# A change to a kernel

A Trainium2 kernel in raw Bass. Each change is traced through the code before it is run; then its result is given, and at the end why.

## The inputs

From the reference program:

~~~python
kernel_name = 'mk_decoder_preln_d1_seqx_r4_7ee32b'
~~~

The reference program's inputs, by name, type and shape:

~~~text
x: float32 [8, 512, 256]
ctx_1024: float32 [8, 512, 256]
L0_attn_Wq: float32 [16, 256, 16]
L0_attn_bq: float32 [16, 16]
L0_attn_Wk: float32 [16, 256, 16]
L0_attn_bk: float32 [16, 16]
L0_attn_Wv: float32 [16, 256, 16]
L0_attn_bv: float32 [16, 16]
L0_attn_Wo: float32 [256, 256]
L0_attn_bo: float32 [256]
L0_xattn_Wq: float32 [256, 256]
L0_xattn_bq: float32 [256]
L0_xattn_Wk: float32 [256, 256]
L0_xattn_bk: float32 [256]
L0_xattn_Wv: float32 [256, 256]
L0_xattn_bv: float32 [256]
L0_ffn_ln1_scale: float32 [256]
L0_ffn_ln1_shift: float32 [256]
L0_ffn_wq: float32 [256, 256]
L0_ffn_wk: float32 [256, 256]
L0_ffn_wv: float32 [256, 256]
L0_ffn_wo: float32 [256, 256]
L0_ffn_bo: float32 [256]
L0_ffn_ln2_scale: float32 [256]
L0_ffn_ln2_shift: float32 [256]
L0_ffn_gate_w: float32 [256, 8]
L0_ffn_w1: float32 [8, 256, 512]
L0_ffn_w2: float32 [8, 256, 512]
L0_ffn_w3: float32 [8, 512, 256]
~~~

## The kernel

This version passes the check below. Parts that the changes do not touch are left out, as marked.

~~~python
from contextlib import ExitStack
import concourse.bass as bass
from concourse import mybir
ALU = mybir.AluOpType
ACT = mybir.ActivationFunctionType
AX_X = mybir.AxisListType.X
F32 = mybir.dt.float32
F32R = mybir.dt.float32r
BF16 = mybir.dt.bfloat16
I32 = mybir.dt.int32
U32 = mybir.dt.uint32
P = 128
NSEQ = 8
SEQ = 512
D = 256
KC = D // P
TT = SEQ // P
NT = NSEQ * TT
H = 16
DK = D // H
HG = 4
NG = H // HG
EPS = 1e-5
MASKED = -1e30
PAIR_OF_ONES = 1.0019378662109375
E_N = 8
HID = 512
HC = HID // P
MT = (2 * NSEQ * SEQ + E_N * (P - 1)) // P
REGION = NT * P + P
PAD_TILE = E_N * REGION
PLACE, WEIGHT = D, D + 1
ROW = D + 2
def wait(eng, sem, value):
    if not (isinstance(value, int) and value <= 0):
        eng.wait_ge(sem, value)
def wait_apart(eng, sem, value, passed):
    eng.wait_ge(sem, value)
    eng.sem_inc(passed, 1)
SPLIT = ((0, 0), (0, 1), (1, 0))
PRO, FIRST, MID, LAST, DRAIN = -1, 0, 1, NSEQ - 1, NSEQ
def each_body(eng, emit):
    for c in range(-1, NSEQ + 1):
        emit(c, {-1: PRO, 0: FIRST, NSEQ - 1: LAST, NSEQ: DRAIN}.get(c, MID), c % 2)
def runs(kind, off):
    at = {PRO: -1, FIRST: 0, MID: 1, LAST: NSEQ - 1, DRAIN: NSEQ}[kind] + off
    return 0 <= at < NSEQ
class Turns:
    def __init__(self, hooks):
        self.jobs = [(name, off, bank) for at in sorted(hooks) for name, off, bank in hooks[at] if bank is not None]
    def count(self, kind, bank, upto=None):
        n = 0
        for name, off, b in self.jobs:
            if name == upto:
                break
            n += b == bank and runs(kind, off)
        return n
    def before(self, c, kind, name):
        bank = next(b for n, _, b in self.jobs if n == name)
        local = self.count(kind, bank, name)
        pro = self.count(PRO, bank)
        if kind == PRO:
            return local
        if kind == FIRST:
            return pro + local
        first = pro + self.count(FIRST, bank)
        mid = self.count(MID, bank)
        if kind == DRAIN:
            return first + mid * (NSEQ - 2) + self.count(LAST, bank) + local
        return (c - 1) * mid + (first + local)
QROWS = (0, 0, 0, 1, 1, 2)
KROWS = (0, 1, 2, 0, 1, 0)
SROWS = len(QROWS) * DK
MROWS = SROWS + 2
ROW_UNITS = [(0, (0, 1, 2, 3)), (1, (0, 1)), (1, (2, 3))] + [(2, (h,)) for h in range(HG)] + [(3, (h,)) for h in range(HG)]
KEY_UNITS = [(0, (h,)) for h in range(HG)] + [(1, (h,)) for h in range(HG)] + [(2, (0, 1)), (2, (2, 3)), (3, (0, 1, 2, 3))]
NU = len(ROW_UNITS)
assert NU == len(KEY_UNITS)
KEY_DONE = [max(u for u, (kt, _) in enumerate(KEY_UNITS) if kt == t) + 1 for t in range(TT)]
ROW_BANKS = 3
PT_OFF = [HG * sum(SEQ - P * j for j in range(t)) for t in range(TT + 1)]
PV_AT = {1: 0, 4: 1, 7: 2, 9: 3}
VCOLS = 32
def row_before(u, g4):
    return g4 * NU + (u - ROW_BANKS + 1 if u >= ROW_BANKS else {0: 9, 1: 10, 2: 8}[u] + 1 - NU)
ATT_HOOKS = {
# ... lines 87 to 112 left out
ATT_TURNS = Turns(ATT_HOOKS)
PARTS = ("q0", "k0", "q1", "k1")
LAG_ACT, LAG_SPLIT, LAG_STORE = 0, 1, 4
def attention_phase(nc, consts, x_sb, k_rows, values, name, w, x_dram=None, y_sb=None, out_dram=None):
    first = x_dram is not None
    ident, ident_bf, neg_mask, minus_half, eps = (consts[n] for n in ("ident", "ident_bf", "neg_mask", "minus_half", "eps"))
    part_dram = nc.dram_tensor(f"{name}_parts", (2, 4, 3, P, SEQ), BF16).ap()
    max_dram = nc.dram_tensor(f"{name}_max", (NG, 2, HG * TT, P), BF16).ap()
    with ExitStack() as ctx:
        def sb(n, shape, dt=F32):
            return ctx.enter_context(nc.sbuf_tensor(f"{name}_{n}", shape, dt))
        sems = []
        def sem(n):
            sems.append(nc.alloc_semaphore(name=f"{name}_{n}"))
            return sems[-1]
        def pair(n, shape):
            return [sb(f"{n}_{part}", shape, F32R) for part in ("hi", "lo")]
# ... lines 130 to 136 left out
        stats, mv = sb("stats", [P, TT, 6]), sb("mv", [P, TT, 2])
# ... lines 138 to 153 left out
        row_ps = [ctx.enter_context(nc.psum_tensor(f"{name}_row{i}", [P, SEQ], F32)) for i in range(ROW_BANKS)]
        key_ps = [ctx.enter_context(nc.psum_tensor(f"{name}_key{i}", [P, SEQ], F32)) for i in range(2)]
        ctx_ps = ctx.enter_context(nc.psum_tensor(f"{name}_ctx", [P, SEQ], F32))
        misc_ps = [ctx.enter_context(nc.psum_tensor(f"{name}_misc{i}", [P, SEQ], F32)) for i in range(2)]
# ... lines 158 to 170 left out
        LN_ALL, POWS = (4, 1) if first else (4, 5)
        W_ALL, C_ALL = (16 * 6, 16 * 5) if first else (16 * 3, 16 * 4)
        MEMSETS = 2 if first else 1
        passed = consts["passed"]
        misc_full, misc_free = [sem(f"misc_full{i}") for i in range(2)], [sem(f"misc_free{i}") for i in range(2)]
# ... lines 176 to 178 left out
        BIAS_FULL, BIAS_DONE, FOLD_FULL = (0, 1, 2) if first else (1, 2, 3)
        stream_done, stream_out = (None, None) if first else (sem("stream_done"), sem("stream_out"))
        def slots(c, kind):
            for g in range(NG):
                row = (c, g) if runs(kind, 0) else None
                back2 = (c, g - 2) if g >= 2 else (c - 1, g + 2)
                key = back2 if runs(kind, 0 if g >= 2 else -1) else None
                back3 = (c, 0) if g == 3 else (c - 1, g + 1)
                pv = back3 if runs(kind, 0 if g == 3 else -1) else None
                yield g, row, key, pv
        def hooks(c, kind, g, step):
            for job, off, bank in ATT_HOOKS.get((g, step), []):
                if runs(kind, off):
                    turn = ATT_TURNS.before(c, kind, job) if bank is not None else None
                    yield job, c + off, bank, turn
        def late_hooks(c, kind, g, at, lag, flush=True):
            if lag <= at < NU:
                yield from hooks(c, kind, g, at - lag)
            if at == (NU - 1 if flush else NU):
                for step in range(NU - lag, NU):
                    yield from hooks(c, kind, g, step)
        def tiles(c):
            return bass.ds(c * TT, TT)
        def load_head_weights(eng, n):
            for kc in range(KC):
                eng.dma_start(w_loaded[n][:, kc, :].rearrange("p (h k) -> p h k", h=H),
                              w[("wq", "wk", "wv")[n]][:, kc * P:(kc + 1) * P, :].rearrange("h p k -> p h k")).then_inc(weights_in, 16)
        with nc.Block() as block:
            @block.sync
            def _(sp):
                def load_x(c, parity):
                    sp.dma_start(x_sb[:, tiles(c), :],
                                 x_dram[bass.ds(c, 1), :, :].rearrange("o (t p) d -> p (o t) d", p=P)).then_inc(x_in[parity], 16)
                def load_column(dst, src):
                    sp.dma_start(dst, src, allow_slow_non_contiguous=True).then_inc(consts_in, 16)
# ... lines 214 to 224 left out
                def store_parts(c, j, parity):
                    sp.wait_ge(low_done, c * 4 + (j + 1))
                    sp.dma_start(part_dram[parity, j].rearrange("s p t -> p s t"), parts[j][:]).then_inc(parts_out[parity][j // 2], 16)
                def load_rows(c, g, parity):
                    wait_apart(sp, parts_out[parity][g // 2], (c - parity) * 16 + 32, passed["sp"])
                    wait(sp, key_scores, ((c - 1) * NG + (g + 1)) * NU)
                    for rows, order, j0 in ((q_rows, QROWS, 0), (k_rows, KROWS, 1)):
                        src = part_dram[parity, j0 + g // 2 * 2]
                        for r, part in enumerate(order):
                            sp.dma_start(rows[g][r * DK:(r + 1) * DK, :, :],
                                         src[part, (g % 2) * 64:(g % 2) * 64 + 64, :].rearrange("(h d) t -> d h t", h=HG)
                                         ).then_inc(rows_in[g], 16)
                def body(c, kind, parity):
                    if first and kind in (PRO, FIRST):
                        for b in range(2, 4) if kind == PRO else range(4, NSEQ):
                            wait(sp, x_in[b % 2], b // 2 * 16)
                            load_x(b, b % 2)
                    for g, row, key, pv in slots(c, kind):
                        for step in range(NU):
                            for job, b, bank, turn in hooks(c, kind, g, step):
                                if job[:2] == "mt":
                                    mg = int(job[2])
                                    sp.wait_ge(misc_free[1], turn + 1)
                                    sp.dma_start(max_dram[mg].rearrange("s r t -> (s r) t"), max_rows[:]).then_inc(max_out[mg % 2], 16)
                                    sp.wait_ge(max_out[mg % 2], (b * 2 + (mg // 2 + 1)) * 16)
# ... lines 250 to 285 left out
                def key_unit(c, g, u):
                    kt, heads = KEY_UNITS[u]
                    n = SEQ - kt * P
                    out = key_ps[(u + g) % 2]
                    if u == 0:
                        pe.wait_ge(max_in[g], (c + 1) * 16)
                    wait(pe, exp_done, (c * NG + g) * NU + (u - 1))
                    for k, h in enumerate(heads):
                        mm = pe.matmul(out[:, k * n:(k + 1) * n], k_rows[g][0:MROWS, h, kt * P:(kt + 1) * P],
                                       q_rows[g][0:MROWS, h, kt * P:SEQ], start=True, stop=True, skip_group_check=True)
                    mm.then_inc(key_scores, 1)
                def pv(c, g, kt, parity):
                    if kt == 0:
                        wait(pe, ctx_out, c * NG + g)
                    pe.wait_ge(mask_done, (c * NG + g) * TT + (kt + 1))
                    p = probs[g % 2][:, PT_OFF[kt]:PT_OFF[kt + 1]].rearrange("p (h n) -> p h n", h=HG)
                    for h in range(HG):
                        mm = pe.matmul(ctx_ps[VCOLS * h:VCOLS * (h + 1), kt * P:SEQ], values[parity][:, kt, g * HG + h, :],
                                       p[:, h, :], start=(kt == 0), stop=(kt == TT - 1), skip_group_check=True)
                    if kt == TT - 1:
                        mm.then_inc(pv_done, 1)
                def transposes(out, pieces, sem_):
                    for k, piece in enumerate(pieces):
                        mm = pe.transpose(out[:, k * P:(k + 1) * P], piece, ident[:])
                    mm.then_inc(sem_, 1)
                def split_product(out, lhs, rhs, sem_=None):
                    for kc in range(KC):
                        for a, b in SPLIT:
                            mm = pe.matmul(out, lhs(kc, a), rhs(kc, b), start=(kc == 0 and a == b), stop=(kc == KC - 1 and a == 1),
                                           skip_group_check=True)
                    if sem_ is not None:
                        mm.then_inc(sem_, 1)
                def product(out, lhs, rhs, sem_=None):
                    for kc in range(KC):
                        mm = pe.matmul(out, lhs(kc), rhs(kc), start=(kc == 0), stop=(kc == KC - 1), skip_group_check=True)
                    if sem_ is not None:
                        mm.then_inc(sem_, 1)
# ... lines 323 to 384 left out
            def _(act):
# ... lines 386 to 401 left out
                def exp_unit(c, g, u):
                    kt, heads = KEY_UNITS[u]
                    n = SEQ - kt * P
                    if u == 0:
                        wait(act, pv_done, c * NG + (g - 1))
                    act.wait_ge(key_scores, (c * NG + g) * NU + (u + 1))
                    at = PT_OFF[kt] + heads[0] * n
                    act.activation(probs[g % 2][:, at:at + len(heads) * n], key_ps[(u + g) % 2][:, 0:len(heads) * n],
                                   ACT.Exp, scale=DK ** -0.5).then_inc(exp_done, 1)
                def body(c, kind, parity):
                    for g, row, key, pvg in slots(c, kind):
                        for step in range(NU):
                            if key:
                                exp_unit(*key, step)
                            for job, b, bank, turn in late_hooks(c, kind, g, step, LAG_ACT):
                                if bank is None or job[:2] in ("ut", "wo"):
                                    continue
                                k = int(job[2]) if len(job) == 3 else int(job[1])
                                act.wait_ge(misc_full[bank], turn + 1)
                                src, free = misc_ps[bank], misc_free[bank]
                                if job[:2] == "mt":
# ... lines 423 to 441 left out
            def _(dve):
# ... lines 443 to 449 left out
                def ln_stats(b, n, src):
                    base = b * LN_ALL + n * 4
                    for t in range(TT):
                        ins = dve.bn_stats(stats[:, t, :], src(t))
                    ins.then_inc(ln_steps, 1)
                    wait_apart(dve, ln_steps, base + 1, passed["dve"])
                    for t in range(TT):
                        ins = dve.bn_aggr(mv[:, t, :], stats[:, t, :])
                    ins.then_inc(ln_steps, 1)
                    dve.wait_ge(ln_steps, base + 2)
                    dve.tensor_scalar(var_eps[:], mv[:, :, 1], EPS, None, ALU.add).then_inc(ln_steps, 1)
                def ln_apply(b, n, src, dst):
                    dve.wait_ge(rstd_done, b * POWS + (n + 1))
                    for t in range(TT):
                        ins = dve.tensor_scalar(dst(t), src(t), mv[:, t, 0:1], rstd[:, t:t + 1], ALU.subtract, ALU.mult)
                    ins.then_inc(norm_done, 1)
                def split(b, bank, turn, j):
                    dve.wait_ge(part_high, b * 4 + (j + 1))
                    wait(dve, low_done, b * 4 + (j - 1))
                    dve.scalar_tensor_tensor(out=rest32[j % 2][:], in0=misc_ps[bank][:], scalar=bias[:, j % 2, j // 2:j // 2 + 1],
                                             in1=parts[j][:, 0, :], op0=ALU.add, op1=ALU.subtract).then_inc(misc_free[bank], 1)
                def max_to_parts(b, g):
                    g4 = b * NG + g
                    mflat = maxes[g % 2][:].rearrange("p h t -> p (h t)")
                    m = HG * TT
                    dve.wait_ge(row_max, (g4 + 1) * NU)
                    dve.tensor_copy(max_parts[:, 0:m], mflat).then_inc(max_steps, 1)
                    dve.wait_ge(max_steps, g4 * 2 + 1)
                    dve.tensor_tensor(max_parts[:, m:2 * m], mflat, max_parts[:, 0:m], ALU.subtract).then_inc(max_steps, 1)
                def body(c, kind, parity):
                    for g, row, key, pvg in slots(c, kind):
# ... lines 481 to 499 left out
                        for step in range(NU):
# ... lines 501 to 507 left out
                            for job, b, bank, turn in late_hooks(c, kind, g, step, LAG_SPLIT):
                                if job in PARTS:
                                    split(b, bank, turn, PARTS.index(job))
                                elif job[:2] == "ht":
                                    k = int(job[2])
                                    dve.wait_ge(ht_high, b * 2 + (k + 1))
                                    dve.tensor_tensor(ht[1][:, k, :], misc_ps[bank][:], ht[0][:, k, :], ALU.subtract).then_inc(misc_free[bank], 1)
                            for job, b, bank, turn in hooks(c, kind, g, step):
                                xt = (lambda t: x_sb[:, b * TT + t, :])
# ... lines 517 to 527 left out
                                elif job[:2] == "ut":
                                    k = int(job[2])
                                    dve.wait_ge(misc_full[bank], turn + 1)
                                    src = misc_ps[bank][:].rearrange("p (t h n) -> p t h n", t=TT, h=HG)
                                    dve.reciprocal(sums[:], src[:, :, :, DK]).then_inc(sums_done, 1)
                                    dve.wait_ge(sums_done, b * NG + (k + 1))
                                    dve.tensor_tensor(
                                        ctx_tok[:, :, k * HG * DK:(k + 1) * HG * DK].rearrange("p t (h n) -> p t h n", h=HG),
                                        src[:, :, :, 0:DK], sums[:].unsqueeze(3).to_broadcast([P, TT, HG, DK]),
                                        ALU.mult).then_inc(misc_free[bank], 1)
                                elif job in ("wo0", "wo1"):
                                    k = int(job[2])
                                    dve.wait_ge(misc_full[bank], turn + 1)
                                    dve.wait_ge(resid_done, b + 1)
                                    xs = x_sb[:, bass.ds(b * TT + 2 * k, 2), :]
                                    src = misc_ps[bank][:].rearrange("p (t n) -> p t n", t=2)
                                    if first:
                                        dve.tensor_tensor(xs, src, xs, ALU.add).then_inc(misc_free[bank], 1)
                                    else:
                                        ys = y_sb[:, bass.ds(b * TT + 2 * k, 2), :]
                                        dve.tensor_tensor(ys, src, ys, ALU.add).then_inc(misc_free[bank], 1)
                                        dve.wait_ge(misc_free[bank], turn + 1)
                                        dve.tensor_tensor(xs, ys, xs, ALU.add).then_inc(stream_done, 1)
                each_body(dve, body)
            @block.gpsimd
            def _(pool):
# ... lines 554 to 557 left out
                def body(c, kind, parity):
                    for g, row, key, pvg in slots(c, kind):
                        for step in range(NU):
                            if key:
                                kc_, kg = key
                                for kt in range(TT):
                                    if step == KEY_DONE[kt] - 1:
                                        wait_apart(pool, exp_done, (kc_ * NG + kg) * NU + KEY_DONE[kt], passed["pool"])
                                        p = probs[kg % 2][:, PT_OFF[kt]:PT_OFF[kt + 1]].rearrange("p (h n) -> p h n", h=HG)[:, :, 0:P]
                                        pool.affine_select(out=p, in_=p, compare_op=ALU.is_ge, fill=0.0, base=0,
# ... lines 568 to 598 left out
                            for job, b, bank, turn in late_hooks(c, kind, g, step, LAG_SPLIT):
                                if job in PARTS:
                                    j = PARTS.index(job)
                                    wait_apart(pool, misc_free[bank], turn + 1, passed["pool"])
                                    pool.tensor_copy(parts[j][:, 1, :], rest32[j % 2][:]).then_inc(mid_done, 1)
                                    pool.wait_ge(mid_done, b * 4 + (j + 1))
# ... lines 605 to 607 left out
def make_constants(nc, ctx):
    ident = ctx.enter_context(nc.sbuf_tensor("ident", [P, P], F32))
    ident_bf = ctx.enter_context(nc.sbuf_tensor("ident_bf", [P, P], BF16))
    neg_mask = ctx.enter_context(nc.sbuf_tensor("neg_mask", [P, P], BF16))
    minus_half = ctx.enter_context(nc.sbuf_tensor("minus_half", [P, 1], F32))
    eps = ctx.enter_context(nc.sbuf_tensor("eps", [P, 1], F32))
    filled = ctx.enter_context(nc.semaphore("filled"))
    passed = {e: ctx.enter_context(nc.semaphore(f"passed_{e}")) for e in ("sp", "dve", "pool", "act")}
    with nc.Block() as block:
        @block.gpsimd
        def _(pool):
            pool.memset(minus_half[:], -0.5)
            pool.memset(eps[:], EPS)
            pool.memset(ident[:], 0.0)
            pool.memset(ident_bf[:], 0.0)
            pool.memset(neg_mask[:], 0.0).then_inc(filled, 1)
            pool.wait_ge(filled, 1)
            for t in (ident, ident_bf):
                pool.affine_select(out=t[:], in_=t[:], compare_op=ALU.not_equal, fill=1.0, base=0,
                                   pattern=[[-1, P]], channel_multiplier=1)
            pool.affine_select(out=neg_mask[:], in_=neg_mask[:], compare_op=ALU.is_ge, fill=MASKED, base=0,
                               pattern=[[-1, P]], channel_multiplier=1).then_inc(filled, 1)
    neg_mask = neg_mask[:].unsqueeze(1).to_broadcast([P, HG, P])
    return dict(ident=ident, ident_bf=ident_bf, neg_mask=neg_mask, minus_half=minus_half, eps=eps, passed=passed)
CROSS_HOOKS = {
    (0, 0): [("stats", 1, None), ("ct0", 1, 0)],
    (0, 1): [("ct1", 1, 1)],
    (1, 0): [("norm", 1, None)],
    (1, 1): [("k0", 1, 0)],
    (1, 2): [("k1", 1, 1)],
    (2, 0): [("ht0", 1, 0)],
    (2, 1): [("ht1", 1, 1)],
    (2, 2): [("v0", 1, 0)],
    (3, 0): [("q0", 1, 0)],
    (3, 1): [("q1", 1, 1)],
    (3, 2): [("v1", 1, 1)],
}
CROSS_TURNS = Turns(CROSS_HOOKS)
CROSS_STEPS = 3
def cross_phase(nc, consts, x_sb, y_sb, w, ctx_dram, past_sems, w_hidden, split_dram):
    ident, minus_half = consts["ident"], consts["minus_half"]
    with ExitStack() as ctx:
        def sb(n, shape, dt=F32):
            return ctx.enter_context(nc.sbuf_tensor(f"cross_{n}", shape, dt))
        def psum(n):
            return [ctx.enter_context(nc.psum_tensor(f"cross_{n}{i}", [P, SEQ], F32)) for i in range(2)]
        def sem(n):
            return ctx.enter_context(nc.semaphore(f"cross_{n}"))
        def pair(n, shape):
            return [sb(f"{n}_{part}", shape, F32R) for part in ("hi", "lo")]
        w_rows = [sb(f"{n}_rows", [P, KC, D]) for n in ("wq", "wk", "wv")]
        w_turned = [pair(f"{n}_turned", [P, KC, D]) for n in ("wq", "wk", "wv")]
        bq, bk, bv_row = sb("bq", [P, KC]), sb("bk", [P, KC]), sb("bv_row", [P, D])
        stats, mv = sb("stats", [P, TT, 6]), sb("mv", [P, TT, 2])
# ... lines 662 to 666 left out
        k_t = [pair(f"k_t{i}", [P, KC, SEQ]) for i in range(2)]
        values = [pair(f"values{i}", [P, TT, D]) for i in range(2)]
        row_max, minus_max = sb("row_max", [P, 2]), sb("minus_max", [P, 2])
        sums, inv_sums = sb("sums", [P, TT]), sb("inv_sums", [P, TT])
        probs = [sb(f"probs{i}", [P, SEQ]) for i in range(2)]
        probs_t = [pair(f"probs_t{i}", [P, TT, P]) for i in range(2)]
        score_ps, turn_ps, out_ps, misc_ps = psum("score"), psum("turn"), psum("out"), psum("misc")
        weights_in, w_full, w_high, w_ready = sem("weights_in"), sem("w_full"), sem("w_high"), sem("w_ready")
        turn_high, misc_high, bias_added = sem("turn_high"), [sem(f"misc_high{i}") for i in range(2)], sem("bias_added")
        ctx_loaded = [sem(f"ctx_loaded{i}") for i in range(2)]
        ln_steps, rstd_done = sem("ln_steps"), sem("rstd_done")
        scores_done, max_done, minus_done, exp_done = sem("scores_done"), sem("max_done"), sem("minus_done"), sem("exp_done")
        turn_full, turn_free, out_full, inv_done, out_free = (sem(n) for n in ("turn_full", "turn_free", "out_full", "inv_done", "out_free"))
        misc_full, misc_free = [sem(f"misc_full{i}") for i in range(2)], [sem(f"misc_free{i}") for i in range(2)]
        passed = consts["passed"]["dve"]
        W_ALL = 6 * 16
        spare = y_sb[:].rearrange("p t d -> p (t d)")
        whole = [spare[:, i * HID:(i + 1) * HID] for i in range(2)]
        halves = [[spare[:, (2 + 2 * i + k) * HID:(3 + 2 * i + k) * HID].bitcast(F32R) for k in range(2)] for i in range(2)]
        whole_in, halves_out = [sem(f"whole_in{i}") for i in range(2)], [sem(f"halves_out{i}") for i in range(2)]
        whole_high, whole_low = sem("whole_high"), sem("whole_low")
        CHUNKS = 2 * E_N * KC
        assert CHUNKS == NSEQ * TT
        def slots(c, kind):
            for qt in range(TT):
                score = (c, qt) if runs(kind, 0) else None
                turn = ((c, qt - 1) if qt >= 1 else (c - 1, TT - 1)) if runs(kind, 0 if qt >= 1 else -1) else None
                out = ((c, qt - 2) if qt >= 2 else (c - 1, qt + 2)) if runs(kind, 0 if qt >= 2 else -1) else None
                yield qt, score, turn, out
        def hooks(c, kind, g, step):
            for job, off, bank in CROSS_HOOKS.get((g, step), []):
                if runs(kind, off):
                    turn = CROSS_TURNS.before(c, kind, job) if bank is not None else None
                    yield job, c + off, bank, turn
        with nc.Block() as block:
            @block.sync
            def _(sp):
# ... lines 704 to 711 left out
                def load_whole(n):
                    wait(sp, whole_low, n - 1)
                    sp.dma_start(whole[n % 2], w_hidden[n // KC % 2][n // (2 * KC), n % KC * P:(n % KC + 1) * P, :]).then_inc(whole_in[n % 2], 16)
                def store_halves(n):
                    sp.wait_ge(whole_low, n + 1)
                    for k in range(2):
                        sp.dma_start(split_dram[n // (2 * KC), :, k, n // KC % 2, n % KC, :], halves[n % 2][k].bitcast(F32)).then_inc(halves_out[n % 2], 16)
                load_whole(0)
                load_whole(1)
                for c in range(-1, NSEQ):
                    for qt in range(TT):
                        n = c * TT + qt
                        if n >= 0:
                            store_halves(n)
                            if n + 2 < CHUNKS:
                                load_whole(n + 2)
                        if qt == 0 and c + 3 < NSEQ:
                            sp.wait_ge(misc_free[1], CROSS_TURNS.before(c, {-1: PRO, 0: FIRST}.get(c, MID), "ct1") + 1)
                            sp.dma_start(ctx_in_sb[(c + 3) % 2][:], ctx_dram[c + 3].rearrange("(t p) d -> p t d", p=P)).then_inc(ctx_loaded[(c + 3) % 2], 16)
                for i in range(2):
                    sp.wait_ge(halves_out[i], CHUNKS * 16)
            @block.tensor
            def _(pe):
                pe.wait_ge(weights_in, W_ALL)
# ... lines 736 to 741 left out
                pe.wait_ge(w_ready, 3)
                def product(out, n, lhs, rhs, sem_=None):
                    for kc in range(n):
                        for a, b in SPLIT:
                            mm = pe.matmul(out, lhs(kc, a), rhs(kc, b), start=(kc == 0 and a == b), stop=(kc == n - 1 and a == 1),
                                           skip_group_check=True)
                    if sem_ is not None:
                        mm.then_inc(sem_, 1)
                def body(c, kind, parity):
                    for qt, score, turn_, out_ in slots(c, kind):
                        for step in range(CROSS_STEPS):
                            if step == 0 and score:
                                n = c * TT + qt
                                wait(pe, exp_done, n - 1)
                                product(score_ps[qt % 2][:], KC, lambda kc, i: q_t[parity][i][:, kc, qt * P:(qt + 1) * P],
                                        lambda kc, i: k_t[parity][i][:, kc, :], scores_done)
                            if step == 1 and turn_:
                                tc, tq = turn_
                                n = tc * TT + tq
                                pe.wait_ge(exp_done, n + 1)
                                wait(pe, turn_free, n - 1)
                                for kt in range(TT):
                                    mm = pe.transpose(turn_ps[tq % 2][:, kt * P:(kt + 1) * P], probs[tq % 2][:, kt * P:(kt + 1) * P], ident[:])
                                mm.then_inc(turn_full, 1)
                            if step == 2 and out_:
                                oc, oq = out_
                                n = oc * TT + oq
                                op = parity if qt >= 2 else 1 - parity
                                pe.wait_ge(turn_free, n + 1)
                                wait(pe, out_free, n - 1)
                                product(out_ps[oq % 2][:, 0:D], TT, lambda kt, i: probs_t[oq % 2][i][:, kt, :], lambda kt, i: values[op][i][:, kt, :],
                                        out_full)
                            for job, b, bank, turn in hooks(c, kind, qt, step):
                                if bank is None:
                                    continue
                                out, full = misc_ps[bank], misc_full[bank]
                                wait(pe, misc_free[bank], turn)
                                k = int(job[-1])
                                if job[:2] == "ct":
# ... lines 781 to 786 left out
                                    pe.wait_ge(ln_steps, (b + 1) * 4)
                                    for t in range(TT):
                                        mm = pe.transpose(out[:, t * P:(t + 1) * P], hn[:, t, k * P:(k + 1) * P], ident[:])
                                    mm.then_inc(full, 1)
                                elif job[0] in "qk":
                                    if k == 0:
                                        pe.wait_ge(misc_free[1], CROSS_TURNS.before(c, kind, job[0] + "1"))
                                    src, wt = (ht, w_turned[0]) if job[0] == "q" else (ctx_t, w_turned[1])
                                    product(out[:], KC, lambda kc, i: wt[i][:, kc, k * P:(k + 1) * P], lambda kc, i: src[i][:, kc, :], full)
                                else:
                                    for t in range(2):
                                        product(out[:, t * D:(t + 1) * D], KC, lambda kc, i: ctx_t[i][:, kc, (2 * k + t) * P:(2 * k + t + 1) * P],
                                                lambda kc, i: w_turned[2][i][:, kc, :], full if t == 1 else None)
                each_body(pe, body)
            @block.scalar
            def _(act):
# ... lines 803 to 806 left out
                def body(c, kind, parity):
                    for qt, score, turn_, out_ in slots(c, kind):
                        for step in range(CROSS_STEPS):
# ... lines 810 to 814 left out
                            if step == 1 and turn_:
                                tc, tq = turn_
                                act.wait_ge(turn_full, tc * TT + tq + 1)
                                act.activation(probs_t[tq % 2][0][:].rearrange("p t n -> p (t n)"), turn_ps[tq % 2][:], ACT.Copy).then_inc(turn_high, 1)
                            for job, b, bank, turn in hooks(c, kind, qt, step):
                                if bank is None:
                                    continue
                                k = int(job[-1])
                                act.wait_ge(misc_full[bank], turn + 1)
                                src, high = misc_ps[bank], misc_high[bank]
                                if job[:2] in ("ct", "ht"):
# ... lines 826 to 832 left out
                        if score:
                            n = c * TT + qt
                            act.wait_ge(whole_in[n % 2], (n // 2 + 1) * 16)
                            wait(act, halves_out[n % 2], n // 2 * 32)
                            act.activation(halves[n % 2][0], whole[n % 2], ACT.Copy).then_inc(whole_high, 1)
                each_body(act, body)
            @block.vector
            def _(dve):
                def low(out, src, high):
                    return dve.tensor_tensor(out, src, high, ALU.subtract)
# ... lines 843 to 846 left out
                def body(c, kind, parity):
                    for qt, score, turn_, out_ in slots(c, kind):
                        for step in range(CROSS_STEPS):
                            if step == 0 and score:
                                n = c * TT + qt
                                dve.wait_ge(scores_done, n + 1)
                                dve.tensor_reduce(row_max[:, qt % 2:qt % 2 + 1], score_ps[qt % 2][:], AX_X, ALU.max).then_inc(max_done, 1)
                                dve.wait_ge(max_done, n + 1)
                                dve.tensor_scalar(minus_max[:, qt % 2:qt % 2 + 1], row_max[:, qt % 2:qt % 2 + 1], -1.0, None, ALU.mult).then_inc(minus_done, 1)
                            if step == 1 and turn_:
                                tc, tq = turn_
                                dve.wait_ge(turn_high, tc * TT + tq + 1)
                                hi, lo = (part[:].rearrange("p t n -> p (t n)") for part in probs_t[tq % 2])
                                low(lo, turn_ps[tq % 2][:], hi).then_inc(turn_free, 1)
                            if step == 2 and out_:
                                oc, oq = out_
                                n = oc * TT + oq
                                dve.wait_ge(bias_added, oc + 1)
                                dve.wait_ge(exp_done, n + 1)
                                dve.reciprocal(inv_sums[:, oq:oq + 1], sums[:, oq:oq + 1]).then_inc(inv_done, 1)
                                dve.wait_ge(inv_done, n + 1)
                                dve.wait_ge(out_full, n + 1)
                                xs = x_sb[:, oc * TT + oq, :]
                                dve.scalar_tensor_tensor(out=xs, in0=out_ps[oq % 2][:, 0:D], scalar=inv_sums[:, oq:oq + 1], in1=xs,
                                                         op0=ALU.mult, op1=ALU.add).then_inc(out_free, 1)
                            for job, b, bank, turn in hooks(c, kind, qt, step):
                                xt = (lambda t: x_sb[:, b * TT + t, :])
                                if job == "stats":
                                    for t in range(TT):
                                        ins = dve.bn_stats(stats[:, t, :], xt(t))
# ... lines 877 to 888 left out
                                else:
                                    k = int(job[-1])
                                    dve.wait_ge(misc_high[bank], turn + 1)
                                    src = misc_ps[bank]
                                    if job[:2] in ("ct", "ht"):
# ... lines 894 to 898 left out
                                    else:
                                        dst, bias = (q_t, bq) if job[0] == "q" else (k_t, bk)
                                        hi, lo = (part[:, k, :] for part in dst[1 - parity])
                                        ins = dve.scalar_tensor_tensor(out=lo, in0=src[:], scalar=bias[:, k:k + 1], in1=hi, op0=ALU.add,
                                                                       op1=ALU.subtract)
                                    ins.then_inc(misc_free[bank], 1)
                each_body(dve, body)
            @block.gpsimd
            def _(pool):
                nc.clear_and_free_semaphores(past_sems)
                pool.wait_ge(weights_in, W_ALL)
                def body(c, kind, parity):
                    if runs(kind, 1):
# ... lines 912 to 915 left out
                        xs = x_sb[:, bass.ds(b * TT, TT), :]
                        pool.tensor_tensor(xs, xs, bv_row[:].unsqueeze(1).to_broadcast([P, TT, D]), ALU.add).then_inc(bias_added, 1)
                    if runs(kind, 0):
                        for qt in range(TT):
# ... lines 920 to 924 left out
    def __init__(self, tensor):
        self.flat, self.at = tensor[:].rearrange("p t d -> p (t d)"), 0
    def take(self, a, b):
        self.at += a * b
        assert self.at <= NT * D
        return self.flat[:, self.at - a * b:self.at].rearrange("p (a b) -> p a b", a=a)
def routing_phase(nc, ctx, consts, x_sb, y_sb, w, sorted_dram, result_dram, weights, split_dram):
    ident, minus_half = consts["ident"], consts["minus_half"]
    def keep(n, shape, dt=F32):
        return ctx.enter_context(nc.sbuf_tensor(f"moe_{n}", shape, dt))
    tile_expert, tile_row = keep("tile_expert", [1, MT + 1], I32), keep("tile_row", [1, MT + 1], I32)
    ln_scale, ln_shift = keep("ln_scale", [P, KC]), keep("ln_shift", [P, KC])
    with ExitStack() as inner:
        def sb(n, shape, dt=F32):
            return inner.enter_context(nc.sbuf_tensor(f"route_{n}", shape, dt))
        def sem(n):
            return inner.enter_context(nc.semaphore(f"route_{n}"))
        def psum(n):
            return inner.enter_context(nc.psum_tensor(f"route_{n}", [P, SEQ], F32))
        gate = sb("gate", [P, KC, E_N])
        stats, mv = sb("stats", [P, TT, 6]), sb("mv", [P, TT, 2])
# ... lines 946 to 964 left out
        turn_ps = [[psum(f"turn{i}{k}") for k in range(2)] for i in range(2)]
# ... lines 966 to 976 left out
        MADE_ALL = 5
        STEPS = 9
        with nc.Block() as block:
# ... lines 980 to 997 left out
            def _(pool):
# ... lines 999 to 1025 left out
                for i in range(2):
                    pool.wait_ge(scattered[i], NSEQ // 2 * 2 * TT * 16)
            @block.tensor
            def _(pe):
# ... lines 1030 to 1060 left out
                def body(c, kind, parity):
                    if runs(kind, 0):
                        act.wait_ge(diff_done, c + 1)
                        act.activation(ratio[:], diff[:], ACT.Exp).then_inc(ratio_done, 1)
                    if runs(kind, 1):
                        b, i = c + 1, 1 - parity
                        act.wait_ge(turned, b + 1)
                        for kc in range(KC):
                            ins = act.activation(ht[i][:, kc, :], turn_ps[i][kc][:], ACT.Identity, scale=ln_scale[:, kc:kc + 1],
                                                 bias=ln_shift[:, kc:kc + 1])
                        ins.then_inc(ht_done, 1)
                        act.activation(rows[i][1][:, :, 0:D], rows[i][0][:, :, 0:D], ACT.Copy).then_inc(copied, 1)
# ... lines 1073 to 1096 left out
                        def done(ins, apart=False):
                            nonlocal step
                            step += 1
                            ins.then_inc(steps, 1)
                            if apart:
                                wait_apart(dve, steps, c * STEPS + step, passed)
                            else:
                                dve.wait_ge(steps, c * STEPS + step)
# ... lines 1105 to 1147 left out
                def done(ins):
                    nonlocal step
                    step += 1
                    ins.then_inc(steps, 1)
                    dve.wait_ge(steps, step)
# ... lines 1153 to 1172 left out
def expert_phase(nc, consts, x_sb, weights, tile_expert, tile_row, ln_scale, ln_shift, sorted_dram, result_dram, out_dram):
# ... lines 1174 to 1176 left out
    with ExitStack() as ctx:
        def sb(n, shape, dt=F32):
            return [ctx.enter_context(nc.sbuf_tensor(f"expert_{n}{i}", shape, dt)) for i in range(2)]
        spare = Spare(x_sb)
        def two(a, b):
            return [spare.take(a, b) for i in range(2)]
        def psum(n, count):
            return [ctx.enter_context(nc.psum_tensor(f"expert_{n}{i}", [P, HID], F32)) for i in range(count)]
        def sem(n):
            return ctx.enter_context(nc.semaphore(f"expert_{n}"))
# ... lines 1187 to 1191 left out
        turn_ps, a_ps, b_ps, ht_ps, out_ps = psum("turn", 1), psum("a", 2), psum("b", 2), psum("ht", 1), psum("out", 2)
# ... lines 1193 to 1200 left out
        def copy_out(eng, half):
            eng.wait_ge(stored[0], (MT // 2 + 1) * 16)
            eng.wait_ge(stored[1], MT // 2 * 16)
            for c in range(half * NSEQ // 2, (half + 1) * NSEQ // 2):
                eng.dma_start(out_dram[c], result_dram[c * SEQ:(c + 1) * SEQ, :]).then_inc(copied_out[half], 16)
            eng.wait_ge(copied_out[half], NSEQ // 2 * 16)
        def each_step(eng, emit):
            for j in range(-2, 2):
                emit(j, j % 2)
            with eng.Fori(0, MT // 2 - 2) as i:
                for k in range(2):
                    emit(i * 2 + (k + 2), k)
            for j in range(MT - 3, MT):
                emit(j, j % 2)
        def parts(j):
            static = isinstance(j, int)
            return (j + 2 if not static or j < MT - 2 else None,
                    j + 1 if not static or -1 <= j < MT - 1 else None,
                    j if not static or j >= 0 else None)
# ... lines 1220 to 1223 left out
                def row(j):
                    return sp.value_load(tile_row[0:1, bass.ds(j, 1)], min_val=0, max_val=PAD_TILE)
                def load(j, k):
                    sp.dma_start(rows[k], sorted_dram[bass.ds(row(j), P), 0:D]).then_inc(rows_in[k], 16)
                def load_meta(j, k):
                    wait(sp, stored[k], (j - k) * 8)
                    sp.dma_start(meta[k][:], sorted_dram[bass.ds(row(j), P), D:ROW]).then_inc(meta_in[k], 16)
                def tile(j, k):
                    if not isinstance(j, int) or j + 2 <= MT - 1:
                        sp.wait_ge(turned, j + 1)
                        load(j + 2, k)
                    load_meta(j, k)
# ... lines 1236 to 1247 left out
                def scatter(j, k):
                    pool.wait_ge(result_done, j + 1)
                    wait(pool, stored[1 - k], (j - k) * 8 + (16 if k else 0))
                    wait_apart(pool, meta_in[k], (j - k) * 8 + 16, passed)
                    pool.indirect_dma_start(out=result_dram, out_offset=bass.IndirectOffsetOnAxis(ap=meta[k][:, 0:1].bitcast(U32), axis=0),
                                            in_=result[k], in_offset=None, compute_op=ALU.add).then_inc(stored[k], 16)
# ... lines 1254 to 1264 left out
                def expert(j):
                    return pe.value_load(tile_expert[0:1, bass.ds(j, 1)], min_val=0, max_val=E_N - 1)
# ... lines 1267 to 1335 left out
def decoder_layer(nc, a, out_dram):
    with ExitStack() as ctx:
        x_sb = ctx.enter_context(nc.sbuf_tensor("x_sb", [P, NT, D], F32))
        y_sb = ctx.enter_context(nc.sbuf_tensor("y_sb", [P, NT, D], F32))
        sorted_dram = nc.dram_tensor("sorted_rows", (PAD_TILE + P, ROW), F32).ap()
        split_dram = nc.dram_tensor("split_weights", (E_N, P, 2, 2, KC, HID), F32).ap()
        result_dram = nc.dram_tensor("result_rows", ((NT + 1) * P, D), F32).ap()
        consts = make_constants(nc, ctx)
        with ExitStack() as shared:
            k_rows = [shared.enter_context(nc.sbuf_tensor(f"k_rows{g}", [MROWS, HG, SEQ], BF16)) for g in range(NG)]
            values = [shared.enter_context(nc.sbuf_tensor(f"values{i}", [P, TT, H, VCOLS], F32)) for i in range(2)]
# ... lines 1347 to 1352 left out
        with ExitStack() as moe:
            hidden_w = moe.enter_context(nc.sbuf_tensor("hidden_w", [P, E_N, 2, 2, KC, HID], F32R))
            weights = {"in": moe.enter_context(nc.semaphore("expert_weights_in")), "hidden": hidden_w,
# ... lines 1356 to 1359 left out
_INS = ["x", "ctx_1024"] + ["L0_attn_" + n for n in ("Wq", "bq", "Wk", "bk", "Wv", "bv", "Wo", "bo")] + [
    "L0_xattn_" + n for n in ("Wq", "bq", "Wk", "bk", "Wv", "bv")] + [
    "L0_ffn_" + n for n in ("ln1_scale", "ln1_shift", "wq", "wk", "wv", "wo", "bo", "ln2_scale", "ln2_shift", "gate_w", "w1", "w2", "w3")]
def kernel(**inputs):
# ... lines 1364 to 1369 left out
    for name in _INS:
        a = _np.ascontiguousarray(inputs[name])
        arrays[f"in_{name}_dram"] = a
        args[name] = nc.dram_tensor(f"in_{name}_dram", a.shape, _mybir.dt.from_np(a.dtype), kind="ExternalInput").ap()
    out = nc.dram_tensor("out_0_dram", (NSEQ, SEQ, D), F32, kind="ExternalOutput").ap()
# ... lines 1375 to 1378 left out
~~~

## The check

Each version is built for the chip and then run in the instruction-level simulator with its race detector on. The run must end, and the outputs must be finite and agree with the reference within bounds. A version can fail by a data race, a semaphore race, a deadlock, NaN or inf, wrong values, a read of memory that it has not written, or a refusal by the build. The simulator fills memory that was never written with NaN and refuses most reads of bytes that still belong to an earlier tile. The race detector takes semaphore waits and drains, with what follows from them, as order. Queue order serves between TensorE's matmuls and transposes, except in the row-tile case below; on another engine it does not order a compute instruction's write after an earlier compute instruction's read, whatever the distance. It also counts as data races, when nothing orders them, two engines on one PSUM bank and 32-partition quadrant, reads included; two matmuls from different row tiles of one tiling mode into one bank and quadrant; and two Pool instructions in which different Q7 cores both read or both write the same 16 partitions, the cores being counted from each operand's start partition. A wait on an engine's compute instruction covers its earlier compute instructions. Most reads of SBUF or PSUM bytes last written under another tensor's name are refused, padding included.

## Change 1, to the kernel above

~~~diff
--- before.py
+++ after.py
@@ -42,6 +42,8 @@
 def each_body(eng, emit):
     for c in range(-1, NSEQ + 1):
         emit(c, {-1: PRO, 0: FIRST, NSEQ - 1: LAST, NSEQ: DRAIN}.get(c, MID), c % 2)
+def kind_of(c):
+    return {-1: PRO, 0: FIRST, NSEQ - 1: LAST, NSEQ: DRAIN}.get(c, MID)
 def runs(kind, off):
     at = {PRO: -1, FIRST: 0, MID: 1, LAST: NSEQ - 1, DRAIN: NSEQ}[kind] + off
     return 0 <= at < NSEQ
@@ -630,18 +632,19 @@
     neg_mask = neg_mask[:].unsqueeze(1).to_broadcast([P, HG, P])
     return dict(ident=ident, ident_bf=ident_bf, neg_mask=neg_mask, minus_half=minus_half, eps=eps, passed=passed)
 CROSS_HOOKS = {
-    (0, 0): [("stats", 1, None), ("ct0", 1, 0)],
+    (0, 0): [("stats", 1, None), ("ct0", 1, 2)],
     (0, 1): [("ct1", 1, 1)],
     (1, 0): [("norm", 1, None)],
     (1, 1): [("k0", 1, 0)],
-    (1, 2): [("k1", 1, 1)],
-    (2, 0): [("ht0", 1, 0)],
-    (2, 1): [("ht1", 1, 1)],
-    (2, 2): [("v0", 1, 0)],
-    (3, 0): [("q0", 1, 0)],
-    (3, 1): [("q1", 1, 1)],
-    (3, 2): [("v1", 1, 1)],
+    (1, 2): [("k1", 1, 2)],
+    (2, 0): [("ht0", 1, 1)],
+    (2, 1): [("ht1", 1, 0)],
+    (2, 2): [("v0", 1, 2)],
+    (3, 0): [("q0", 1, 1)],
+    (3, 1): [("q1", 1, 0)],
+    (3, 2): [("v1", 1, 2)],
 }
+CROSS_BANK = {name: bank for jobs in CROSS_HOOKS.values() for name, _, bank in jobs if bank is not None}
 CROSS_TURNS = Turns(CROSS_HOOKS)
 CROSS_STEPS = 3
 def cross_phase(nc, consts, x_sb, y_sb, w, ctx_dram, past_sems, w_hidden, split_dram):
@@ -649,8 +652,8 @@
     with ExitStack() as ctx:
         def sb(n, shape, dt=F32):
             return ctx.enter_context(nc.sbuf_tensor(f"cross_{n}", shape, dt))
-        def psum(n):
-            return [ctx.enter_context(nc.psum_tensor(f"cross_{n}{i}", [P, SEQ], F32)) for i in range(2)]
+        def psum(n, count):
+            return [ctx.enter_context(nc.psum_tensor(f"cross_{n}{i}", [P, SEQ], F32)) for i in range(count)]
         def sem(n):
             return ctx.enter_context(nc.semaphore(f"cross_{n}"))
         def pair(n, shape):
@@ -670,14 +673,15 @@
         sums, inv_sums = sb("sums", [P, TT]), sb("inv_sums", [P, TT])
         probs = [sb(f"probs{i}", [P, SEQ]) for i in range(2)]
         probs_t = [pair(f"probs_t{i}", [P, TT, P]) for i in range(2)]
-        score_ps, turn_ps, out_ps, misc_ps = psum("score"), psum("turn"), psum("out"), psum("misc")
+        score_ps, turn_ps, misc_ps = psum("score", 2), psum("turn", 2), psum("misc", 3)
+        out_ps = psum("out", 1)[0]
         weights_in, w_full, w_high, w_ready = sem("weights_in"), sem("w_full"), sem("w_high"), sem("w_ready")
-        turn_high, misc_high, bias_added = sem("turn_high"), [sem(f"misc_high{i}") for i in range(2)], sem("bias_added")
+        turn_high, misc_high, bias_added = sem("turn_high"), [sem(f"misc_high{i}") for i in range(3)], sem("bias_added")
         ctx_loaded = [sem(f"ctx_loaded{i}") for i in range(2)]
         ln_steps, rstd_done = sem("ln_steps"), sem("rstd_done")
         scores_done, max_done, minus_done, exp_done = sem("scores_done"), sem("max_done"), sem("minus_done"), sem("exp_done")
         turn_full, turn_free, out_full, inv_done, out_free = (sem(n) for n in ("turn_full", "turn_free", "out_full", "inv_done", "out_free"))
-        misc_full, misc_free = [sem(f"misc_full{i}") for i in range(2)], [sem(f"misc_free{i}") for i in range(2)]
+        misc_full, misc_free = [sem(f"misc_full{i}") for i in range(3)], [sem(f"misc_free{i}") for i in range(3)]
         passed = consts["passed"]["dve"]
         W_ALL = 6 * 16
         spare = y_sb[:].rearrange("p t d -> p (t d)")
@@ -726,7 +730,7 @@
                             if n + 2 < CHUNKS:
                                 load_whole(n + 2)
                         if qt == 0 and c + 3 < NSEQ:
-                            sp.wait_ge(misc_free[1], CROSS_TURNS.before(c, {-1: PRO, 0: FIRST}.get(c, MID), "ct1") + 1)
+                            sp.wait_ge(misc_free[CROSS_BANK["ct1"]], CROSS_TURNS.before(c, kind_of(c), "ct1") + 1)
                             sp.dma_start(ctx_in_sb[(c + 3) % 2][:], ctx_dram[c + 3].rearrange("(t p) d -> p t d", p=P)).then_inc(ctx_loaded[(c + 3) % 2], 16)
                 for i in range(2):
                     sp.wait_ge(halves_out[i], CHUNKS * 16)
@@ -752,6 +756,9 @@
                         for step in range(CROSS_STEPS):
                             if step == 0 and score:
                                 n = c * TT + qt
+                                if qt == 0:
+                                    for need in ("q0", "q1", "k0", "k1"):
+                                        pe.wait_ge(misc_free[CROSS_BANK[need]], CROSS_TURNS.before(c - 1, kind_of(c - 1), need) + 1)
                                 wait(pe, exp_done, n - 1)
                                 product(score_ps[qt % 2][:], KC, lambda kc, i: q_t[parity][i][:, kc, qt * P:(qt + 1) * P],
                                         lambda kc, i: k_t[parity][i][:, kc, :], scores_done)
@@ -767,9 +774,12 @@
                                 oc, oq = out_
                                 n = oc * TT + oq
                                 op = parity if qt >= 2 else 1 - parity
+                                if oq == 0:
+                                    for need in ("v0", "v1"):
+                                        pe.wait_ge(misc_free[CROSS_BANK[need]], CROSS_TURNS.before(oc - 1, kind_of(oc - 1), need) + 1)
                                 pe.wait_ge(turn_free, n + 1)
-                                wait(pe, out_free, n - 1)
-                                product(out_ps[oq % 2][:, 0:D], TT, lambda kt, i: probs_t[oq % 2][i][:, kt, :], lambda kt, i: values[op][i][:, kt, :],
+                                wait(pe, out_free, n)
+                                product(out_ps[:, 0:D], TT, lambda kt, i: probs_t[oq % 2][i][:, kt, :], lambda kt, i: values[op][i][:, kt, :],
                                         out_full)
                             for job, b, bank, turn in hooks(c, kind, qt, step):
                                 if bank is None:
@@ -790,7 +800,8 @@
                                     mm.then_inc(full, 1)
                                 elif job[0] in "qk":
                                     if k == 0:
-                                        pe.wait_ge(misc_free[1], CROSS_TURNS.before(c, kind, job[0] + "1"))
+                                        for need in ("ht0", "ht1") if job[0] == "q" else ("ct0", "ct1"):
+                                            pe.wait_ge(misc_free[CROSS_BANK[need]], CROSS_TURNS.before(c, kind, need) + 1)
                                     src, wt = (ht, w_turned[0]) if job[0] == "q" else (ctx_t, w_turned[1])
                                     product(out[:], KC, lambda kc, i: wt[i][:, kc, k * P:(k + 1) * P], lambda kc, i: src[i][:, kc, :], full)
                                 else:
@@ -867,7 +878,7 @@
                                 dve.wait_ge(inv_done, n + 1)
                                 dve.wait_ge(out_full, n + 1)
                                 xs = x_sb[:, oc * TT + oq, :]
-                                dve.scalar_tensor_tensor(out=xs, in0=out_ps[oq % 2][:, 0:D], scalar=inv_sums[:, oq:oq + 1], in1=xs,
+                                dve.scalar_tensor_tensor(out=xs, in0=out_ps[:, 0:D], scalar=inv_sums[:, oq:oq + 1], in1=xs,
                                                          op0=ALU.mult, op1=ALU.add).then_inc(out_free, 1)
                             for job, b, bank, turn in hooks(c, kind, qt, step):
                                 xt = (lambda t: x_sb[:, b * TT + t, :])
~~~

### Trace

1. The hunks in order.
 - `kind_of(c)`: new helper with the dict of `each_body`.
 - `CROSS_HOOKS`: same jobs, steps and offsets. Bank 0 holds k0, ht1, q1. Bank 1 holds ct1, ht0, q0. Bank 2 holds ct0, k1, v0, v1. `CROSS_BANK` maps name to bank.
 - `psum(n, count)`: score 2, turn 2, misc 3, out 1. `out_ps` becomes one tensor.
 - `misc_high`, `misc_full`, `misc_free`: three semaphores each.
 - SP: wait before the `ctx_in_sb` load goes through `CROSS_BANK["ct1"]`.
 - PE scores: at `qt == 0`, waits for q0, q1, k0, k1 of body c-1.
 - PE out: at `oq == 0`, waits for v0, v1 of body oc-1; `out_free` wait rises from n-1 to n.
 - PE q/k: at `k == 0`, waits on ht0/ht1 or ct0/ct1 instead of `misc_free[1]`.
 - DVE: reads `out_ps[:, 0:D]`.

2. PSUM space: each tensor is [128, 512] fp32, 2 KiB per partition, one bank. 2 + 2 + 3 + 1 = 8 banks, exactly the eight that the Trainium skill's PSUM page gives. It fits.

3. Do the counts in `Turns` still match the increments? All jobs have offset 1, so `runs(kind, 1)` is true for PRO (0), FIRST (1) and MID (2), and false for LAST (8) and DRAIN (9). Per body the banks see 3, 3 and 4 jobs. In PRO, bank 2 gives ct0 0, k1 1, v0 2, v1 3. FIRST: 4 to 7. MID c=1: first = 8, (c-1)*4 = 0, so 8 to 11. c=6: 20 + 8 = 28 to 31. Banks 0 and 1: PRO 0 to 2, FIRST 3 to 5, c=6: 15 + 6 = 21 to 23. The sequence has no gap. Every printed job exit on DVE ends in one `ins.then_inc(misc_free[bank], 1)`; the lines that write `high` (826-832) are left out and take `misc_high[bank]` from the printed assignment.

4. Is each misc bank rewritten only after its readers? PE does `wait(pe, misc_free[bank], turn)`. Example at c=0: k1 has turn 5 on bank 2 and needs five frees, the fifth being ct0 of this body. v0 needs 6, v1 needs 7, and the next ct0 (c=1) needs 8. The free comes from DVE, which waited `misc_high[bank] >= turn + 1`, which comes from ACT, which waited `misc_full[bank] >= turn + 1`. PE, ACT and DVE are chained on the bank, with no overlap of ACT and DVE reads.

5. RAW for k0: does PE see both ctx_t halves? At PRO, ct0 asks bank 2 for 1 and ct1 asks bank 1 for 1. Each free follows DVE's low half, which itself followed ACT's high half. k1 and the v jobs come later on PE. For q0 in PRO: ht0 is local 1 on bank 1, wait 2; ht1 is local 1 on bank 0, wait 2. Both ht halves are ready. The lost `misc_free[1]` wait is thus replaced by two exact ones.

6. RAW for scores: body 0, qt 0 asks with c-1 = -1, kind PRO: q0 bank 1 >= 3, q1 bank 0 >= 3, k0 bank 0 >= 1, k1 bank 2 >= 2. In body 7 the argument is c-1 = 6, MID: q0 bank 1 >= 24, q1 bank 0 >= 24, k1 bank 2 >= 30. The final totals are 24, 24 and 32, so all can be met. qt 1 to 3 follow on PE behind these waits.

7. RAW for values: oq 0 occurs at qt 2 with oc = c. c=0: v0 bank 2 >= 3, v1 bank 2 >= 4. c=7: 31 and 32, and bank 2 ends at 32. Met. Outputs of body c-1 at qt 0 and 1 stand behind the earlier wait. In DRAIN only oq 2 and 3 run, so `kind_of(7)` is never asked for a hook count.

8. WAR on the operands: can ACT overwrite ctx_t, ht, q_t, k_t or values while PE still reads? ACT waits on `misc_full` of the new job, incremented by a PE matmul. The Trainium skill's TensorE page says MATMULs start and complete in program order, so every earlier PE reader is finished. ct0(b+1) comes after v1(b) on PE; ht0 after the earlier q1; v0 at (2,2) after the outputs of body c-1 at (0,2) and (1,2). Each holds.

9. WAR between ACT's high half and DVE's earlier read of it: ctx_t and ht are single buffers. ct0(b) on bank 2 waited for v1(b-1) to be freed by DVE, later on DVE than ct0(b-1). ct1(b) on bank 1 waited for q0(b-1), later than ct1(b-1). ht0(b) waited for ct1(b); ht1(b) for k0(b). Each wait is on a DVE instruction later than the old read, and a wait covers that engine's earlier instructions. q_t, k_t and values, with two copies, have still more distance. `hn` is rewritten by norm after DVE passed ht1(b-1), hence after the PE transposes.

10. Single `out_ps`: PE asks `out_free >= n` before output n. At n=0 the wait is skipped; at n=1 it needs DVE's read of output 0; at n=31 it needs 31. DVE's `scalar_tensor_tensor` follows `out_full >= n + 1`. So PE writes and DVE reads alternate on the bank. Only columns 0:256 are written and read, and the group opens with start on (0,0).

11. Can the stricter waits close a cycle? Output n-1 on DVE stands one slot earlier than PE's output n; its needs are `exp_done`, `out_full` of n-1 and `bias_added`, whose Pool add belongs to body oc-1. DVE's ct1 stands at (0,1), before the out step (0,2), and needs only ACT's high and PE's ct1, both issued already. PE then waits at (1,1). Before that point DVE needs scores of qt 1, issued by PE at (1,0), and its turn at (0,1). PE q0 at (3,0) waits on (2,0) and (2,1): DVE's work between needs the turn at (2,1) and the outputs at (1,2), both issued earlier. Scores at (c,0) need body c-1's hooks, likewise earlier. Every wait points backward; no cycle in the printed lines.

12. SP: `ctx_in_sb[(c + 3) % 2]` is last read by ct0/ct1 of b = c+1. Bank 1 at c=-1: >= 1, at c=0: >= 4, at c=4: 9 + 6 + 1 = 16. ct1's free implies its transpose finished, and ct0's before it. The bank 1 index is correct.

13. Semaphores: three more, each family with one incrementing engine, never reset in the phase; a wait for a lower value after a higher one (k0 after q1 on bank 0) passes. The total cannot be formed from the printed lines; the growth is small. The weight turning (736-741, 803-806, 843-846) is left out, so whether it indexes `out_ps` is not visible. PE's first misc job follows `pe.wait_ge(w_ready, 3)`.

14. Forecast: no fault was found. The riskiest new access is PE rewriting the single out bank, closed by `wait(pe, out_free, n)`; next is the score read of q_t and k_t, closed by the four `need` waits. The remaining risk lies in the left-out lines. The version should pass.

Verdict before the run: it passes the check (chance of passing: 90 in 100).

### Result

The version passed the check. It also gave the right result on a Trainium2 chip.

## Why change 1 passed

A near version failed with a data race:

~~~text
PsumBankConflict: PSUM bank conflict (core 0): PE WRITE(cross_out0) and the earlier DVE READ(cross_out0) both use PSUM bank 7, partitions 0-31, and nothing orders them: the earlier instruction is DVE instruction #685 and engine PE is only synchronized with DVE instructions through #683.
[cut]
~~~

From that version to this one:

~~~diff
--- before.py
+++ after.py
@@ -675,6 +675,5 @@
         probs_t = [pair(f"probs_t{i}", [P, TT, P]) for i in range(2)]
         score_ps, turn_ps, misc_ps = psum("score", 2), psum("turn", 2), psum("misc", 3)
-        out_both = psum("out", 1)[0]
-        out_ps = [out_both[:, i * D:(i + 1) * D] for i in range(2)]
+        out_ps = psum("out", 1)[0]
         weights_in, w_full, w_high, w_ready = sem("weights_in"), sem("w_full"), sem("w_high"), sem("w_ready")
         turn_high, misc_high, bias_added = sem("turn_high"), [sem(f"misc_high{i}") for i in range(3)], sem("bias_added")
@@ -780,6 +779,6 @@
                                         pe.wait_ge(misc_free[CROSS_BANK[need]], CROSS_TURNS.before(oc - 1, kind_of(oc - 1), need) + 1)
                                 pe.wait_ge(turn_free, n + 1)
-                                wait(pe, out_free, n - 1)
-                                product(out_ps[oq % 2], TT, lambda kt, i: probs_t[oq % 2][i][:, kt, :], lambda kt, i: values[op][i][:, kt, :],
+                                wait(pe, out_free, n)
+                                product(out_ps[:, 0:D], TT, lambda kt, i: probs_t[oq % 2][i][:, kt, :], lambda kt, i: values[op][i][:, kt, :],
                                         out_full)
                             for job, b, bank, turn in hooks(c, kind, qt, step):
@@ -880,5 +879,5 @@
                                 dve.wait_ge(out_full, n + 1)
                                 xs = x_sb[:, oc * TT + oq, :]
-                                dve.scalar_tensor_tensor(out=xs, in0=out_ps[oq % 2], scalar=inv_sums[:, oq:oq + 1], in1=xs,
+                                dve.scalar_tensor_tensor(out=xs, in0=out_ps[:, 0:D], scalar=inv_sums[:, oq:oq + 1], in1=xs,
                                                          op0=ALU.mult, op1=ALU.add).then_inc(out_free, 1)
                             for job, b, bank, turn in hooks(c, kind, qt, step):
~~~

The place most likely to break is the single out bank. Before the change `out_ps` had two PSUM tensors, one bank each, and `wait(pe, out_free, n - 1)` was enough: PE could write output n while DVE still read output n-1 in the other bank. Now both use one bank, and `wait(pe, out_free, n)` holds PE until DVE's `scalar_tensor_tensor` of output n-1 has completed. `dve.wait_ge(out_full, n + 1)` orders the other direction.

The near version put the two outputs in the column halves of `out_both` and kept `n - 1`. That wait covers only DVE's read of output n-2. The bytes were disjoint, yet the message reports PE WRITE and DVE READ of `cross_out0` in bank 7, partitions 0-31, with DVE #685 unordered and PE synchronized only through #683. Likely #685 is the read of output n-1; the message does not name the output.

The deciding rule is stated by the check and by the Trainium skill's PSUM page: two engines must be kept apart per bank and 32-partition quadrant, whatever the columns. The page measured the collision as a hardware error with wrong data. The near version itself was not run on a chip as far as is printed.

The bank moves of the misc jobs hold because the q/k, score and value waits name each producer through `CROSS_BANK`.

The trace in hindsight. The forecast was right. Step 10 decided it: PE writes and DVE reads alternate through `out_free >= n` and `out_full >= n + 1`. Steps 5 to 7 close the bank moves, and their counts recompute: 24, 24 and 32 frees in all.

Step 11 is false in "Before that point DVE needs scores of qt 1": DVE's ct1 job at (0,1) precedes its `tensor_reduce` at (1,0), so freeing ct1 needs no qt 1 scores. The absence of a cycle still holds.

Steps 3 and 13 met left-out lines. The result settles the doubt whether the left-out weight turning or the unformed semaphore total would break the build or the run.

To carry over. When two alternating PSUM tensors are merged into one bank, check that the writer waits for the immediately preceding read, even if the two outputs use disjoint columns. When jobs change banks, check that each consumer waits on the bank its producer now uses.
